# A change to a kernel

A Trainium2 kernel in Tile. Each change is traced through the code before it is run; then its result is given, and at the end why.

## The inputs

The reference program's inputs, by name, type and shape:

~~~text
L0_attn_x: float32 [1, 1024, 256]
L0_attn_Wq: float32 [256, 2048]
L0_attn_Wk: float32 [256, 512]
L0_attn_Wv: float32 [256, 512]
L0_attn_Wo: float32 [2048, 256]
L0_attn_lam: float32 [16]
L0_ffn_gate_w: float32 [704, 256]
L0_ffn_up_w: float32 [704, 256]
L0_ffn_down_w: float32 [256, 704]
L0_ffn_gate_s: float32 [704]
L0_ffn_up_s: float32 [704]
L0_ffn_down_s: float32 [256]
L1_attn_Wq: float32 [256, 2048]
L1_attn_Wk: float32 [256, 2048]
L1_attn_Wv: float32 [256, 2048]
L1_attn_conv_q: float32 [2048, 4]
L1_attn_conv_k: float32 [2048, 4]
L1_attn_conv_v: float32 [2048, 4]
L1_attn_A_log: float32 [1, 1, 16, 1]
L1_attn_Wfa: float32 [256, 128]
L1_attn_Wfb: float32 [128, 2048]
L1_attn_dt_bias: float32 [2048]
L1_attn_Wb: float32 [256, 16]
L1_attn_Wga: float32 [256, 128]
L1_attn_Wgb: float32 [128, 2048]
L1_attn_norm_w: float32 [128]
L1_attn_Wo: float32 [2048, 256]
L1_ffn_lut: float32 [16]
L1_ffn_gate_idx: int32 [688, 256]
L1_ffn_up_idx: int32 [688, 256]
L1_ffn_down_idx: int32 [256, 688]
~~~

## The kernel

This version passes the check below. Parts that the changes do not touch are left out, as marked.

~~~python
from contextlib import ExitStack
import ml_dtypes
import numpy as np
import concourse.bass as bass
import concourse.tile as tile
from concourse import mybir
from concourse._compat import with_exitstack
F32 = mybir.dt.float32
I32 = mybir.dt.int32
BF16 = mybir.dt.bfloat16
AF = mybir.ActivationFunctionType
ALU = mybir.AluOpType
AX = mybir.AxisListType
PSUM = bass.MemoryType.PSUM
P = 128
T = 1024
D = 256
NT = T // P
KC = D // P
PAD = 64
HD = 128
NH = 16
NKV = 4
SUB = 64
I0 = 704
I1 = 688
NI = 6
NLUT = 16
LN_EPS = 1e-5
LEVELS = (1, 2, 4, 8, 16, 32, 64)
NL = len(LEVELS)
HG = 4
BLK = 16
NG = NH // HG
NEG = -1e30
C_GS, C_US, C_DTB, C_CQ = 0, NI, 2 * NI, 2 * NI + NH
C_CK, C_CV = C_CQ + 4 * NH, C_CQ + 8 * NH
N_PP = C_CQ + 12 * NH
B_ALOG, B_LUT, B_NW, B_DS = 0, NH, NH + NLUT, NH + NLUT + HD
N_BC = B_DS + D
K_ID, K_M = 0, P
K_T = P + NL * 64
N_K = K_T + 64
def halves(ap, n):
    return ap.rearrange("p (s two l) -> p s two l", two=2, l=n)
@with_exitstack
def macaron_kernel(ctx, tc, out, a):
    nc = tc.nc
    cpool = ctx.enter_context(tc.tile_pool(name="const", bufs=1))
    xtp = ctx.enter_context(tc.tile_pool(name="xnT", bufs=1))
    x = cpool.tile([P, NT, D], F32, name="x")
# ... lines 52 to 54 left out
    kon = cpool.tile([P, N_K], F32, name="kon")
    nc.sync.dma_start(out=kon, in_=a["konst"])
    pp = cpool.tile([P, N_PP], F32, name="pp")
    nc.sync.dma_start(out=pp, in_=a["perpart"])
    bc = cpool.tile([P, N_BC], F32, name="bc")
    nc.sync.dma_start(out=bc, in_=a["bcast"].partition_broadcast(P))
    ident = kon[:, K_ID : K_ID + P]
    ones = cpool.tile([P, 1], F32, name="ones")
    nc.vector.memset(ones, 1.0)
    w1g = cpool.tile([P, KC, I1], F32, name="w1g")
    w1u = cpool.tile([P, KC, I1], F32, name="w1u")
    w1d = cpool.tile([P, NI, D], F32, name="w1d")
    xnT = xtp.tile([P, KC, PAD + T], F32, name="xnT")
    nc.gpsimd.memset(xnT[:, :, 0:PAD], 0.0)
    def stage_pools(stack):
        pool = lambda name, bufs, **kw: stack.enter_context(
            tc.tile_pool(name=name, bufs=bufs, reuse_waits="tile", **kw)
        )
        return dict(
            ln=pool("ln", 4),
            lnp=pool("lnp", 2, space=PSUM),
            ffh=pool("ffh", 2),
            ffs=pool("ffs", 3),
            ffp=pool("ffp", 2, space=PSUM),
            ffo=pool("ffo", 2, space=PSUM),
        )
    def layernorm(pools, hf):
        lp = pools["ln"]
        mv = lp.tile([P, 4, 2], F32, name="mv")
        for i in range(4):
            st = lp.tile([P, 6], F32, name="st")
            nc.vector.bn_stats(st, x[:, 4 * hf + i, :])
            nc.vector.bn_aggr(mv[:, i, :], st)
        sd = lp.tile([P, 4], F32, name="sd")
        nc.vector.tensor_scalar_add(sd, mv[:, :, 1], LN_EPS)
        nc.scalar.activation(sd, sd, AF.Sqrt)
        rs = lp.tile([P, 4], F32, name="rs")
        nc.vector.reciprocal(rs, sd)
        for i in range(4):
            n = 4 * hf + i
            xn = lp.tile([P, D], F32, name="xn")
# ... lines 96 to 98 left out
            pt = pools["lnp"].tile([P, KC, P], F32, name="pt")
# ... lines 100 to 102 left out
    def ffn(pools, hf, wg, wu, wd, inter, scaled):
        cols = slice(PAD + hf * 512, PAD + (hf + 1) * 512)
        hT = pools["ffh"].tile([P, NI, 512], F32, name="hT")
        for ic in range(NI):
            n = min(P, inter - ic * P)
            cs = slice(ic * P, ic * P + n)
            pg = pools["ffp"].tile([P, 512], F32, name="pg")
            pu = pools["ffp"].tile([P, 512], F32, name="pu")
# ... lines 111 to 115 left out
            sg = pools["ffs"].tile([P, 512], F32, name="sg")
# ... lines 117 to 132 left out
        for i in range(4):
            t = 4 * hf + i
            po = pools["ffo"].tile([P, D], F32, name="po")
# ... lines 136 to 145 left out
    def lut_weights(pool):
        for src, dst in (("gate_idx", w1g), ("up_idx", w1u), ("down_idx", w1d)):
            for c in range(dst.shape[1]):
                for c0 in range(0, dst.shape[2], 512):
                    n = min(512, dst.shape[2] - c0)
                    ix = pool.tile([P, n], I32, name="ix", tag="ix", bufs=2)
                    nc.sync.dma_start(out=ix, in_=a[src][c * P : (c + 1) * P, c0 : c0 + n])
                    acc = dst[:, c, c0 : c0 + n]
                    for k in range(NLUT):
                        lk = bc[:, B_LUT + k : B_LUT + k + 1]
                        to = acc if k == 0 else pool.tile([P, n], F32, name="eq", tag="eq", bufs=3)
# ... lines 157 to 160 left out
    lut = iter(())
    def lut_steps(columns):
        while columns > 0:
            got = next(lut, None)
            if got is None:
                return
            columns -= got
    def attention(wpool):
        win = wpool["win"]
        with tc.tile_pool(name="aqk", reuse_waits="tile", bufs=2) as qp, tc.tile_pool(name="av", reuse_waits="tile", bufs=1
        ) as vp, tc.tile_pool(name="as", reuse_waits="tile", bufs=2) as sp, tc.tile_pool(name="asm", reuse_waits="tile", bufs=4
        ) as small, tc.tile_pool(name="ap", reuse_waits="tile", bufs=2, space=PSUM
        ) as pj, tc.tile_pool(name="asc", reuse_waits="tile", bufs=2, space=PSUM) as psc, tc.tile_pool(name="aout", reuse_waits="tile", bufs=1, space=PSUM
        ) as pao:
            v = vp.tile([P, 2 * NT, NKV * HD], F32, name="v")
            nc.gpsimd.memset(v[0:64, 0, :], 0.0)
            for n in range(NT):
                pv = pj.tile([P, 512], F32, name="pv", tag="pj")
# ... lines 179 to 190 left out
            def rope(dst, w, hcol, hf):
                pr = pj.tile([P, 512], F32, name="pr", tag="pj")
# ... lines 193 to 201 left out
                rot = sp.tile([P, 512], F32, name="rot")
# ... lines 203 to 207 left out
            for g in range(NKV):
                kT = qp.tile([P, PAD + T], F32, name="kT")
                nc.gpsimd.memset(kT[:, 0:PAD], 0.0)
                qTs = []
                for hf in range(2):
                    qT = qp.tile([P, 2, NT, 2, 64], F32, name="qT", bufs=3)
# ... lines 214 to 224 left out
                for n in range(NT):
                    ps = psc.tile([P, 2, 4, P], F32, name="ps")
# ... lines 227 to 248 left out
                    nm = small.tile([P, 8], F32, name="nm")
                    nc.vector.tensor_reduce(nm, ps.rearrange("p s b k -> p (s b) k"), AX.X, ALU.max)
                    nc.vector.tensor_scalar_mul(nm, nm, -(SUB**-0.5))
                    e = sp.tile([P, 2, 4, P], F32, name="e")
                    z = small.tile([P, 2, 4], F32, name="z")
# ... lines 254 to 263 left out
                    lw = small.tile([P, 4], F32, name="lw")
# ... lines 265 to 268 left out
                    d = sp.tile([P, 4, P], F32, name="d")
                    dz = small.tile([P, 4], F32, name="dz")
# ... lines 271 to 282 left out
                    pd = pj.tile([P, 2, 2, P], F32, name="pd", tag="pj")
                    for j in range(4):
                        nc.tensor.transpose(pd[:, j % 2, j // 2, :], d[:, j, :], ident)
                    dT = sp.tile([P, 2, 2, P], F32, name="dT")
                    nc.scalar.copy(dT, pd)
                    pa = pao.tile([P, HG, 2, 64], F32, name="pa")
# ... lines 289 to 296 left out
                    oT = sp.tile([P, HG, P], F32, name="oT")
                    nc.scalar.copy(oT, pa.rearrange("p h r t -> p h (r t)"))
                    po = pao.tile([P, D], F32, name="po")
# ... lines 300 to 309 left out
    with tc.tile_pool(name="w0", bufs=1, side="right") as w0p:
        w0g = w0p.tile([P, KC, I0], F32, name="w0g")
        w0u = w0p.tile([P, KC, I0], F32, name="w0u")
        w0d = w0p.tile([P, NI, D], F32, name="w0d")
# ... lines 314 to 319 left out
        last = I0 - (NI - 1) * P
        nc.sync.dma_start(out=w0d[:last, NI - 1, :], in_=a["down_w"][(NI - 1) * P :, :])
        with tc.tile_pool(name="wa", bufs=1) as wap, tc.tile_pool(
            name="lut", reuse_waits="tile", bufs=1
        ) as lutp:
            wa = {}
            for n, src, wd in (("wv", "aWv", 512), ("wk", "aWk", 512), ("wq", "aWq", 2048)):
                wa[n] = wap.tile([P, KC, wd], F32, name=n)
                nc.sync.dma_start(out=wa[n], in_=a[src].rearrange("(c p) i -> p c i", p=P))
            wa["wo"] = wap.tile([P, NH, D], F32, name="wo")
            nc.sync.dma_start(out=wa["wo"], in_=a["aWo"].rearrange("(h p) d -> p h d", p=P))
            for n in ("cos", "sin"):
                wa[n] = wap.tile([P, T], F32, name=n)
                nc.sync.dma_start(out=wa[n], in_=a[n])
            wa["win"] = wap.tile([P, 2, 512], BF16, name="win")
            nc.sync.dma_start(out=wa["win"], in_=a["win"])
            wa["idb"] = wap.tile([P, P], BF16, name="idb")
            nc.sync.dma_start(out=wa["idb"], in_=a["idb"])
            wa["lam"] = wap.tile([P, NH // 2], F32, name="lam")
# ... lines 339 to 360 left out
        kdw = ctx.enter_context(tc.tile_pool(name="kdw", reuse_waits="tile", bufs=1))
        first = group_weights(nc, kdw, a, 0)
# ... lines 363 to 376 left out
    with ExitStack() as st:
# ... lines 378 to 380 left out
        for hf in range(2):
            ffn(pools, hf, w1g, w1u, w1d, I1, False)
            for n in range(4 * hf, 4 * hf + 4):
                nc.sync.dma_start(out=xo[:, n, :], in_=x[:, n, :])
def right(ap, n):
    return halves(ap, n)[:, :, 1, :]
def left(ap, n):
    return halves(ap, n)[:, :, 0, :]
def group_weights(nc, pool, a, g):
    cs = slice(g * HG * HD, (g + 1) * HG * HD)
    w = {}
    for nm, src in (("k", "dWk"), ("q", "dWq"), ("v", "dWv")):
        w[nm] = pool.tile([P, KC, HG * HD], F32, name=f"w{nm}", bufs=1)
        nc.sync.dma_start(out=w[nm], in_=a[src][:, cs].rearrange("(c p) i -> p c i", p=P))
    for nm, src in (("fb", "dWfb"), ("gb", "dWgb")):
        w[nm] = pool.tile([P, HG * HD], F32, name=f"w{nm}", bufs=1)
        nc.sync.dma_start(out=w[nm], in_=a[src][:, cs])
    w["o"] = pool.tile([P, HG, D], F32, name="wdo", bufs=2)
    nc.sync.dma_start(out=w["o"], in_=a["dWo"][cs, :].rearrange("(h p) d -> p h d", p=P))
    return w
def delta_rule(tc, a, x, xnT, pp, bc, kon, ones, kdw, first):
    nc = tc.nc
    ident = kon[:, K_ID : K_ID + P]
    def over(ap, n):
        return ap.unsqueeze(2).to_broadcast([P, ap.shape[1], n])
    def heads(ap):
        return ap.unsqueeze(1).to_broadcast([P, HG, ap.shape[1]])
    with ExitStack() as ctx:
        cst = ctx.enter_context(tc.tile_pool(name="dc", reuse_waits="tile", bufs=1))
        dram = ctx.enter_context(tc.tile_pool(name="dram", bufs=2, space=bass.MemoryType.DRAM))
        pj = ctx.enter_context(tc.tile_pool(name="dpj", reuse_waits="tile", bufs=2, space=PSUM))
        pmm = ctx.enter_context(tc.tile_pool(name="dpm", reuse_waits="tile", bufs=2, space=PSUM))
        piv = ctx.enter_context(tc.tile_pool(name="dpi", reuse_waits="tile", bufs=2, space=PSUM))
        pst = ctx.enter_context(tc.tile_pool(name="dps", reuse_waits="tile", bufs=2, space=PSUM))
        narrow = ExitStack()
        nar = narrow.enter_context(tc.tile_pool(name="dnar", reuse_waits="tile", bufs=1))
        wfa = nar.tile([P, KC, HD], F32, name="wfa")
        wga = nar.tile([P, KC, HD], F32, name="wga")
        wb = nar.tile([P, KC, NH], F32, name="wb")
        for w, src in ((wfa, "dWfa"), (wga, "dWga"), (wb, "dWb")):
            nc.sync.dma_start(out=w, in_=a[src].rearrange("(c p) i -> p c i", p=P))
        faT = cst.tile([P, T], F32, name="faT")
        gaT = cst.tile([P, T], F32, name="gaT")
        for w, dst in ((wfa, faT), (wga, gaT)):
            for hf in range(2):
                ps = pj.tile([P, 512], F32, name="ps", tag="pj")
# ... lines 427 to 435 left out
        beta = cst.tile([P, NT, NH], F32, name="beta")
        pb = pj.tile([P, NT, NH], F32, name="pb", tag="pj")
# ... lines 438 to 447 left out
        nea = cst.tile([P, NH], F32, name="nea")
# ... lines 449 to 451 left out
        pre = ctx.enter_context(tc.tile_pool(name="dpre", reuse_waits="tile", bufs=2))
        lev = ctx.enter_context(tc.tile_pool(name="dlev", reuse_waits="tile", bufs=2))
        fin = ctx.enter_context(tc.tile_pool(name="dfin", reuse_waits="tile", bufs=2))
        small = ctx.enter_context(tc.tile_pool(name="dsm", reuse_waits="tile", bufs=4))
        blk = ctx.enter_context(tc.tile_pool(name="dblk", reuse_waits="tile", bufs=1))
        turns = []
        for i in range(3):
            turn = {}
            for nm in ("mt16", "mt32"):
                turn[nm] = cst.tile([P, HG, P], F32, name=f"{nm}_{i}")
                nc.gpsimd.memset(turn[nm], 0.0)
            for nm in ("z", "zt"):
                turn[nm] = dram.tile([HG, P, P], F32, name=f"{nm}_{i}", bufs=1)
                nc.sync.dma_start(out=turn[nm].rearrange("h r s -> r h s"), in_=turn["mt16"])
            turns.append(turn)
        vbs = []
        for i in range(2):
            vb = cst.tile([64, 272], F32, name=f"vb{i}")
            nc.gpsimd.memset(vb, 0.0)
            nc.gpsimd.memset(vb[:, 0:256:17], 1.0)
            vbs.append(vb)
        half = cst.tile([P, 8], F32, name="half")
        nc.gpsimd.memset(half, 0.5)
        mhalf = cst.tile([P, HG], F32, name="mhalf")
        nc.gpsimd.memset(mhalf, -0.5)
        def prepare(g, w, pr):
            t0 = pr * 2 * P
            got = {}
            for nm, ccol in (("k", C_CK), ("q", C_CQ), ("v", C_CV)):
                y = pre.tile([P, 2, HG, P], F32, name=nm, bufs={"v": 1, "q": 2, "k": 3}[nm])
                for h in range(HG):
                    ps = pj.tile([P, 512], F32, name="ps", tag="pj")
                    for c in range(KC):
                        nc.tensor.matmul(
                            ps[:, 0 : 2 * P + 3],
                            lhsT=w[nm][:, c, h * HD : (h + 1) * HD],
                            rhs=xnT[:, c, PAD + t0 - 3 : PAD + t0 + 2 * P],
                            start=(c == 0),
# ... lines 490 to 492 left out
                    for i in range(4):
                        col = ccol + (g * HG + h) * 4 + i
                        xi = ps[:, i : i + 2 * P].rearrange("p (c t) -> p c t", t=P)
                        if i == 0:
                            nc.scalar.mul(yh, xi, pp[:, col : col + 1])
                        else:
                            nc.vector.scalar_tensor_tensor(
                                yh, xi, pp[:, col : col + 1], yh, ALU.mult, ALU.add
                            )
                yf = y.rearrange("p c h t -> p (c h t)")
                nc.scalar.activation(yf, yf, AF.Silu)
                got[nm] = y
            pss = pj.tile([P, 2, 2, HG], F32, name="pss", tag="pj")
            for i, nm in enumerate("kq"):
                sq = pre.tile([P, 2, HG, P], F32, name="sq", tag="tmp", bufs=1)
                nc.gpsimd.tensor_mul(sq, got[nm], got[nm])
                for c in range(2):
                    for h in range(HG):
                        nc.tensor.matmul(
                            pss[:, i, c, h : h + 1], lhsT=sq[:, c, h, :], rhs=ones, start=True, stop=True
                        )
            ss = small.tile([P, 2, 2, HG], F32, name="ss")
            nc.vector.tensor_scalar_add(ss, pss, 1e-6)
            cf = small.tile([P, 2, HG], F32, name="cf")
            nc.vector.reciprocal(cf, ss[:, 0])
            nc.vector.tensor_mul(cf, cf, beta[:, 2 * pr : 2 * pr + 2, g * HG : (g + 1) * HG])
            kn = small.tile([P, 2, HG], F32, name="kn")
            nc.gpsimd.tensor_tensor(kn, ss[:, 0], half.rearrange("p (c h) -> p c h", c=2), ALU.pow)
            qe = small.tile([P, 2, HG], F32, name="qe")
            nc.vector.tensor_scalar_mul(qe, ss[:, 1], 1e-6 * HD)
            vs = []
            for c in range(2):
                ptv = pj.tile([P, HG, P], F32, name="ptv", tag="pj")
                for h in range(HG):
                    nc.tensor.transpose(ptv[:, h, :], got["v"][:, c, h, :], ident)
                vt = pre.tile([P, HG, P], F32, name="vt", bufs=4)
                nc.vector.tensor_mul(vt, ptv, over(kn[:, c], P))
                vs.append(vt)
            y = pre.tile([P, 2, HG, P], F32, name="gy", tag="tmp", bufs=1)
            for h in range(HG):
                if h % 2 == 0:
                    pg = pj.tile([P, 2, 2 * P], F32, name="pg", tag="pj")
                nc.tensor.matmul(
                    pg[:, h % 2, :],
                    lhsT=w["fb"][:, h * HD : (h + 1) * HD],
                    rhs=faT[:, t0 : t0 + 2 * P],
                    start=True,
                    stop=True,
                )
                hd = C_DTB + g * HG + h
# ... lines 543 to 548 left out
            e = pre.tile([P, 2, HG, P], F32, name="ge", bufs=1)
# ... lines 550 to 558 left out
            gates = []
            for c in range(2):
                n = 2 * pr + c
                pgo = pj.tile([P, HG, P], F32, name="pgo", tag="pj")
                nc.tensor.matmul(
                    pgo.rearrange("p h t -> p (h t)"),
                    lhsT=gaT[:, n * P : (n + 1) * P],
                    rhs=w["gb"],
                    start=True,
                    stop=True,
                )
                sg = pre.tile([P, HG, P], F32, name="sg", bufs=4)
                nc.scalar.activation(sg, pgo, AF.Sigmoid)
                nc.gpsimd.tensor_mul(sg, sg, heads(bc[:, B_NW : B_NW + HD]))
                gates.append(sg)
            return [
                dict(
                    n=2 * pr + c,
                    w=w,
                    k=got["k"][:, c],
                    q=got["q"][:, c],
                    vs=vs[c],
                    d=e[:, c],
                    cf=cf[:, c],
                    qe=qe[:, c],
                    sg=gates[c],
                )
                for c in range(2)
            ]
        def triangle(u):
            k, q, d = u["k"], u["q"], u["d"]
            flat = lambda t: t.rearrange("p h t -> p (h t)")
            pq = pmm.tile([P, HG, P], F32, name="pq", tag="pm")
            for h in range(HG):
                nc.tensor.matmul(pq[:, h, :], lhsT=k[:, h, :], rhs=q[:, h, :], start=True, stop=True)
            qk = lev.tile([P, HG, P], F32, name="qk", bufs=3)
            nc.vector.tensor_mul(qk, pq, heads(ident))
            kq = lev.tile([P, 2, HG, P], F32, name="kq", bufs=3)
            nc.vector.tensor_mul(kq[:, 0], k, d)
            nc.gpsimd.tensor_mul(kq[:, 1], q, d)
            ml = lev.tile([P, HG, P], F32, name="ml")
            nc.gpsimd.tensor_mul(ml, heads(ident), over(u["cf"], P))
            mt64 = lev.tile([P, HG, 64], F32, name="mt64", bufs=3)
            d = flat(d)
            for i, n in enumerate(LEVELS):
                runs = 64 // n
                pm = pmm.tile([P, HG, 2, 64], F32, name="pm", tag="pm")
                for h in range(HG):
                    nc.tensor.matmul(
                        pm[:, h].rearrange("p b (s l) -> p b s l", l=n),
                        lhsT=k[:, h, :],
                        rhs=kq[:, :, h, :].rearrange("p b (s two l) -> p b s two l", two=2, l=n)[
                            :, :, :, 1, :
                        ],
                        start=True,
                        stop=True,
                    )
                dl, dr = (d.rearrange("p (s two) -> p s two", two=2)[:, :, j] for j in range(2))
                kqr = kq.rearrange("p b h (s two l) -> p b (h s) two l", two=2, l=n)[:, :, :, 1, :]
                nc.vector.tensor_mul(
                    kqr,
                    kqr,
                    dl.unsqueeze(1).unsqueeze(3).to_broadcast([P, 2, HG * runs, n]),
                )
                kl = left(flat(k), n)
                nc.gpsimd.tensor_mul(kl, kl, dr.unsqueeze(2).to_broadcast([P, HG * runs, n]))
                d2 = lev.tile([P, HG * runs], F32, name=f"d{i}", bufs=4 if n == 64 else 2)
                nc.gpsimd.tensor_mul(d2, dl, dr)
                d = d2
                if n == 64:
                    nc.scalar.copy(mt64[0:64], pm[0:64, :, 0, :])
                    nc.scalar.copy(qk[0:64, :, 64:128], pm[0:64, :, 1, :])
                    continue
                mask = kon[:, K_M + i * 64 : K_M + (i + 1) * 64]
                mask4 = heads(mask).rearrange("p h (s l) -> p h s l", l=n)
                pred4 = heads(mask.bitcast(I32)).rearrange("p h (s l) -> p h s l", l=n)
                dst = lambda t: t.rearrange("p h (s two l) -> p h s two l", two=2, l=n)[:, :, :, 1, :]
                src = lambda b: pm[:, :, b, :].rearrange("p h (s l) -> p h s l", l=n)
                if n < BLK:
                    nc.vector.copy_predicated(dst(ml), pred4, src(0))
                else:
                    nc.vector.tensor_mul(dst(u["turn"][f"mt{n}"]), src(0), mask4)
                nc.vector.copy_predicated(dst(qk), pred4, src(1))
            u.update(qk=qk, kt=kq[:, 0], qt=kq[:, 1], d=d, ml=ml, mt64=mt64)
        def blocks(ap):
            return bass.AP(
                tensor=ap.tensor, offset=ap.offset, ap=[[BLK * (P + 1), P // BLK], [P, BLK], [1, BLK]]
            )
        def solve(us, vb):
            xb = blk.tile([64, 272], F32, name="xb")
            for c, u in enumerate(us):
                dm = dram.tile([HG, P, P], F32, name="dm")
                nc.sync.dma_start(out=dm.rearrange("h r s -> r h s"), in_=u["ml"])
                for h in range(HG):
                    q0 = 32 * c + 8 * h
                    nc.sync.dma_start(
                        out=xb[q0 : q0 + 8, 0:256].rearrange("b (i j) -> b i j", j=BLK),
                        in_=blocks(dm[h]),
                    )
            mat = lambda t: t[:, 0:256].rearrange("p (r c) -> p r c", c=BLK)
            two = lambda t: t.rearrange("p (a x) -> p a x", a=2)[:, :, 0:128].rearrange(
                "p a (r c) -> p a r c", c=BLK
            )
            diag = xb[:, 0:256:17]
            nb = blk.tile([64, 272], F32, name="nb")
            nc.vector.scalar_tensor_tensor(
                mat(nb), mat(xb), -1.0, diag.unsqueeze(1).to_broadcast([64, BLK, BLK]), ALU.mult, ALU.mult
            )
            tmp = blk.tile([64, 512], F32, name="tmp")
            v2, n2 = two(vb), two(nb)
            nc.vector.tensor_copy(v2[:, :, 1, 0:1], n2[:, :, 0, 1:2])
            for i in range(2, 8):
                t = tmp[:, 0 : 2 * i * i].rearrange("p (a j r) -> p a j r", a=2, j=i)
                nc.vector.tensor_mul(
                    t,
                    v2[:, :, 0:i, 0:i].rearrange("p a r j -> p a j r"),
                    n2[:, :, 0:i, i].unsqueeze(2).to_broadcast([64, 2, i, i]),
                )
                nc.vector.tensor_reduce(v2[:, :, i, 0:i], t, AX.X, ALU.add)
            vm, nm = mat(vb), mat(nb)
            t = tmp.rearrange("p (s j r) -> p s j r", s=8, j=8)
            low = blk.tile([64, 8, 8], F32, name="low")
            nc.vector.tensor_mul(
                t,
                nm[:, 0:8, 8:16].rearrange("p r s -> p s r").unsqueeze(2).to_broadcast([64, 8, 8, 8]),
                vm[:, 0:8, 0:8].rearrange("p r j -> p j r").unsqueeze(1).to_broadcast([64, 8, 8, 8]),
            )
            nc.vector.tensor_reduce(low, t, AX.X, ALU.add)
            nc.vector.tensor_mul(
                t,
                vm[:, 8:16, 8:16].unsqueeze(2).to_broadcast([64, 8, 8, 8]),
                low.rearrange("p r j -> p j r").unsqueeze(1).to_broadcast([64, 8, 8, 8]),
            )
            nc.vector.tensor_reduce(vm[:, 8:16, 0:8], t, AX.X, ALU.add)
            zb = blk.tile([64, BLK, BLK], F32, name="zb")
            nc.vector.tensor_mul(zb, vm, diag.unsqueeze(1).to_broadcast([64, BLK, BLK]))
            ztb = blk.tile([64, BLK, BLK], F32, name="ztb")
            nc.gpsimd.tensor_mul(
                ztb, vm.rearrange("p i j -> p j i"), diag.unsqueeze(2).to_broadcast([64, BLK, BLK])
            )
            for c, u in enumerate(us):
                for got, to in ((zb, "z"), (ztb, "zt")):
                    full = u["turn"][to]
                    for h in range(HG):
                        q0 = 32 * c + 8 * h
                        nc.sync.dma_start(out=blocks(full[h]), in_=got[q0 : q0 + 8])
                    u[to] = lev.tile([P, HG, P], F32, name=to, bufs=3)
                    nc.sync.dma_start(out=u[to], in_=full.rearrange("h r s -> r h s"))
        def invert(u):
            turn, z, zt = u["turn"], u["z"], u["zt"]
            for n in (16, 32):
                mt = turn[f"mt{n}"]
                pmz = piv.tile([P, HG, P], F32, name="pmz", tag="pi")
                for h in range(HG):
                    nc.tensor.matmul(pmz[:, h, :], lhsT=mt[:, h, :], rhs=z[:, h, :], start=True, stop=True)
                mz = lev.tile([P, HG, P], F32, name="mz")
                nc.scalar.mul(mz, pmz, -1.0)
                dz = piv.tile([P, 2, HG, 64], F32, name="dz", tag="pi")
                for h in range(HG):
                    nc.tensor.matmul(
                        dz[:, 0, h, :].rearrange("p (s l) -> p s l", l=n),
                        lhsT=zt[:, h, :],
                        rhs=left(mz[:, h, :], n),
                        start=True,
                        stop=True,
                    )
                    nc.tensor.matmul(
                        dz[:, 1, h, :].rearrange("p (s l) -> p s l", l=n),
                        lhsT=mz[:, h, :],
                        rhs=right(zt[:, h, :], n),
                        start=True,
                        stop=True,
                    )
                if n == 16:
                    i = LEVELS.index(n)
                    runs4 = lambda ap: ap.rearrange("p h (s l) -> p h s l", l=n)
                    side = lambda t, j: t.rearrange("p h (s two l) -> p h s two l", two=2, l=n)[:, :, :, j, :]
                    pred = lambda c0: runs4(heads(kon[:, c0 : c0 + 64].bitcast(I32)))
                    nc.vector.copy_predicated(side(z, 0), pred(K_T), runs4(dz[:, 0]))
                    nc.vector.copy_predicated(side(zt, 1), pred(K_M + i * 64), runs4(dz[:, 1]))
                else:
                    for j in range(2):
                        lo, hi, c = slice(64 * j, 64 * j + 32), slice(64 * j + 32, 64 * j + 64), slice(32 * j, 32 * j + 32)
                        nc.scalar.copy(z[hi, :, lo], dz[hi, 0, :, c])
                        nc.scalar.copy(zt[lo, :, hi], dz[lo, 1, :, c])
            lo, hi = slice(0, 64), slice(64, 128)
            pmz = piv.tile([P, HG, 64], F32, name="pmz6", tag="pi")
            for h in range(HG):
                nc.tensor.matmul(
                    pmz[hi, h, :], lhsT=u["mt64"][lo, h, :], rhs=z[lo, h, lo], start=True, stop=True
                )
            mz = lev.tile([P, HG, 64], F32, name="mz6", bufs=1)
            nc.scalar.mul(mz[hi], pmz[hi], -1.0)
            dz = piv.tile([P, HG, 64], F32, name="dz6", tag="pi")
            for h in range(HG):
                nc.tensor.matmul(
                    dz[lo, h, :], lhsT=mz[hi, h, :], rhs=zt[hi, h, hi], start=True, stop=True
                )
            nc.scalar.copy(zt[lo, :, hi], dz[lo])
        def advance(u, s):
            qk, kt, qt, ks, d = (u[i] for i in ("qk", "kt", "qt", "k", "d"))
            zt = u["zt"]
            r = vs = u["vs"]
            if s is not None:
                ps = pst.tile([P, HG, P], F32, name="psr", tag="ps")
                for h in range(HG):
                    nc.tensor.matmul(ps[:, h, :], lhsT=kt[:, h, :], rhs=s[:, h, :], start=True, stop=True)
                r = fin.tile([P, HG, P], F32, name="r", bufs=1)
                nc.vector.tensor_sub(r, vs, ps)
            pw = pst.tile([P, HG, P], F32, name="pw", tag="ps")
            for h in range(HG):
                nc.tensor.matmul(pw[:, h, :], lhsT=zt[:, h, :], rhs=r[:, h, :], start=True, stop=True)
            wt = fin.tile([P, HG, P], F32, name="wt")
            nc.scalar.copy(wt, pw)
            new = None
            if u["n"] < NT - 1:
                pk = pst.tile([P, HG, P], F32, name="pk", tag="ps")
                for h in range(HG):
                    nc.tensor.transpose(pk[:, h, :], ks[:, h, :], ident)
                kst = fin.tile([P, HG, P], F32, name="kst", bufs=1)
                nc.scalar.copy(kst, pk)
                pn = pst.tile([P, HG, P], F32, name="pn", tag="ps")
                for h in range(HG):
                    nc.tensor.matmul(pn[:, h, :], lhsT=kst[:, h, :], rhs=wt[:, h, :], start=True, stop=True)
                new = fin.tile([P, HG, P], F32, name="s")
                if s is None:
                    nc.vector.tensor_copy(new, pn)
                else:
                    nc.gpsimd.tensor_mul(new, s, over(d, P))
                    nc.vector.tensor_add(new, new, pn)
            po = pst.tile([P, HG, P], F32, name="pso", tag="ps")
            for h in range(HG):
                if s is not None:
                    nc.tensor.matmul(po[:, h, :], lhsT=qt[:, h, :], rhs=s[:, h, :], start=True, stop=False)
                nc.tensor.matmul(
                    po[:, h, :], lhsT=qk[:, h, :], rhs=wt[:, h, :], start=s is None, stop=True
                )
            o = fin.tile([P, HG, P], F32, name="o")
            nc.scalar.copy(o, po)
            return o, new
        def emit(u, o):
            n = u["n"]
            sq = fin.tile([P, HG, P], F32, name="osq", bufs=1)
            nc.gpsimd.tensor_mul(sq, o, o)
            m = small.tile([P, HG], F32, name="om")
            nc.vector.tensor_reduce(m, sq, AX.X, ALU.add)
            nc.vector.scalar_tensor_tensor(m, m, 1.0 / HD, u["qe"], ALU.mult, ALU.add)
            nc.gpsimd.tensor_tensor(m, m, mhalf, ALU.pow)
            nc.gpsimd.tensor_mul(o, o, over(m, P))
            nc.vector.tensor_mul(o, o, u["sg"])
            pt = pst.tile([P, HG, P], F32, name="pto", tag="ps")
            for h in range(HG):
                nc.tensor.transpose(pt[:, h, :], o[:, h, :], ident)
            oT = fin.tile([P, HG, P], F32, name="oT", bufs=1)
            nc.scalar.copy(oT, pt)
            px = pst.tile([P, D], F32, name="px", tag="ps")
            for h in range(HG):
                nc.tensor.matmul(
                    px, lhsT=oT[:, h, :], rhs=u["w"]["o"][:, h, :], start=(h == 0), stop=(h == HG - 1)
                )
            nc.vector.tensor_add(x[:, n, :], x[:, n, :], px)
        pairs = [(g, pr) for g in range(NG) for pr in range(NT // 2)]
        w, ahead, s = first, [], None
        for i in range(len(pairs) + 1):
            now, ahead = ahead, []
            if i < len(pairs):
                g, pr = pairs[i]
                if g and pr == 0:
                    w = group_weights(nc, kdw, a, g)
                ahead = prepare(g, w, pr)
            for c in range(2):
                if ahead:
                    ahead[c]["turn"] = turns[(2 * i + c) % 3]
                    triangle(ahead[c])
                if now:
                    u = now[c]
                    if u["n"] == 0:
                        s = None
                    invert(u)
                    o, s = advance(u, s)
                    emit(u, o)
            if ahead:
                solve(ahead, vbs[i % 2])
def constants():
    k = np.zeros((P, N_K), np.float32)
    k[:, K_ID : K_ID + P] = np.eye(P)
    p = np.arange(P)
    for i, n in enumerate(LEVELS):
        right = p[(p // n) % 2 == 1]
        left = (p // n) % 2 == 0
        same = (p[:, None] // (2 * n)) == (right[None, :] // (2 * n))
        k[:, K_M + i * 64 : K_M + (i + 1) * 64] = same & left[:, None]
        if n == BLK:
            same = (p[:, None] // (2 * n)) == (p[left][None, :] // (2 * n))
            k[:, K_T : K_T + 64] = same & ~left[:, None]
    row, col = (p % 64)[:, None], p[None, :]
    seen = (col <= row + 64) & (col >= row + 1)
    later = np.where(seen, 0.0, NEG)
    first = np.where(seen & (col >= 64), 0.0, NEG)
    win = np.stack([np.concatenate([first, later] * 2, 1), np.concatenate([later] * 4, 1)], 1)
    inv = (1.0 / np.float32(10000.0) ** (np.arange(0, HD, 2, dtype=np.float32) / HD)).astype(np.float32)
    ang = (np.arange(T, dtype=np.float32)[:, None] * inv[None, :]).astype(np.float32)
    cos, sin = np.cos(ang.astype(np.float64)), np.sin(ang.astype(np.float64))
    cos = np.concatenate([cos, cos], 1).T
    sin = np.concatenate([sin, -sin], 1).T
    bf16 = ml_dtypes.bfloat16
    return k, cos.astype(np.float32), sin.astype(np.float32), win.astype(bf16), np.eye(P).astype(bf16)
def kernel(**inputs):
    import concourse.bacc as bacc
    from concourse.bass_utils import run_bass_kernel_spmd
    v = {k: np.asarray(w) for k, w in inputs.items()}
    def rows(w, n):
        w = np.concatenate([w, np.zeros((n * P - len(w), *w.shape[1:]), w.dtype)])
        return np.ascontiguousarray(np.swapaxes(w.reshape(n, P, *w.shape[1:]), 0, 1)).reshape(P, -1)
# ... lines 873 to 919 left out
    for name, w in arrays.items():
        w = np.ascontiguousarray(w)
        maps[f"in_{name}"] = w
        aps[name] = nc.dram_tensor(
            f"in_{name}", w.shape, mybir.dt.from_np(w.dtype), kind="ExternalInput"
        ).ap()
    out = nc.dram_tensor("out_0", (T, D), F32, kind="ExternalOutput").ap()
# ... lines 927 to 931 left out
~~~

## The check

Each version is built for the chip and then run in the instruction-level simulator with its race detector on. The run must end, and the outputs must be finite and agree with the reference within bounds. A version can fail by a data race, a semaphore race, a deadlock, NaN or inf, wrong values, a read of memory that it has not written, or a refusal by the build. The simulator fills memory that was never written with NaN and refuses most reads of bytes that still belong to an earlier tile. Tile gives a tile its slot at its first write; tiles of one tag take their slots in the order in which the code first writes them, while other ready work may be reordered; a deadlock over slots is found when the kernel is built.

## Change 1, to the kernel above

~~~diff
--- before.py
+++ after.py
@@ -455,7 +455,7 @@
         small = ctx.enter_context(tc.tile_pool(name="dsm", reuse_waits="tile", bufs=4))
         blk = ctx.enter_context(tc.tile_pool(name="dblk", reuse_waits="tile", bufs=1))
         turns = []
-        for i in range(3):
+        for i in range(2):
             turn = {}
             for nm in ("mt16", "mt32"):
                 turn[nm] = cst.tile([P, HG, P], F32, name=f"{nm}_{i}")
@@ -474,11 +474,12 @@
         nc.gpsimd.memset(half, 0.5)
         mhalf = cst.tile([P, HG], F32, name="mhalf")
         nc.gpsimd.memset(mhalf, -0.5)
-        def prepare(g, w, pr):
+        def prepare(us):
+            g, pr, w = us[0]["g"], us[0]["n"] // 2, us[0]["w"]
             t0 = pr * 2 * P
             got = {}
             for nm, ccol in (("k", C_CK), ("q", C_CQ), ("v", C_CV)):
-                y = pre.tile([P, 2, HG, P], F32, name=nm, bufs={"v": 1, "q": 2, "k": 3}[nm])
+                y = pre.tile([P, 2, HG, P], F32, name=nm, bufs={"v": 1, "q": 2, "k": 2}[nm])
                 for h in range(HG):
                     ps = pj.tile([P, 512], F32, name="ps", tag="pj")
                     for c in range(KC):
@@ -499,9 +500,13 @@
                             nc.vector.scalar_tensor_tensor(
                                 yh, xi, pp[:, col : col + 1], yh, ALU.mult, ALU.add
                             )
+                    yield
                 yf = y.rearrange("p c h t -> p (c h t)")
                 nc.scalar.activation(yf, yf, AF.Silu)
                 got[nm] = y
+                for c in range(2):
+                    us[c][nm] = y[:, c]
+                yield
             pss = pj.tile([P, 2, 2, HG], F32, name="pss", tag="pj")
             for i, nm in enumerate("kq"):
                 sq = pre.tile([P, 2, HG, P], F32, name="sq", tag="tmp", bufs=1)
@@ -511,6 +516,7 @@
                         nc.tensor.matmul(
                             pss[:, i, c, h : h + 1], lhsT=sq[:, c, h, :], rhs=ones, start=True, stop=True
                         )
+                yield
             ss = small.tile([P, 2, 2, HG], F32, name="ss")
             nc.vector.tensor_scalar_add(ss, pss, 1e-6)
             cf = small.tile([P, 2, HG], F32, name="cf")
@@ -520,14 +526,15 @@
             nc.gpsimd.tensor_tensor(kn, ss[:, 0], half.rearrange("p (c h) -> p c h", c=2), ALU.pow)
             qe = small.tile([P, 2, HG], F32, name="qe")
             nc.vector.tensor_scalar_mul(qe, ss[:, 1], 1e-6 * HD)
-            vs = []
             for c in range(2):
+                us[c].update(cf=cf[:, c], qe=qe[:, c])
                 ptv = pj.tile([P, HG, P], F32, name="ptv", tag="pj")
                 for h in range(HG):
                     nc.tensor.transpose(ptv[:, h, :], got["v"][:, c, h, :], ident)
                 vt = pre.tile([P, HG, P], F32, name="vt", bufs=4)
                 nc.vector.tensor_mul(vt, ptv, over(kn[:, c], P))
-                vs.append(vt)
+                us[c]["vs"] = vt
+                yield
             y = pre.tile([P, 2, HG, P], F32, name="gy", tag="tmp", bufs=1)
             for h in range(HG):
                 if h % 2 == 0:
@@ -546,6 +553,7 @@
                     AF.Identity,
                     bias=pp[:, hd : hd + 1],
                 )
+                yield
             e = pre.tile([P, 2, HG, P], F32, name="ge", bufs=1)
             ef, yf = (t.rearrange("p c h t -> p (c h t)") for t in (e, y))
             nc.scalar.activation(ef, yf, AF.Abs)
@@ -556,7 +564,9 @@
                 nc.scalar.activation(
                     e[:, :, h, :], y[:, :, h, :], AF.Exp, scale=nea[:, g * HG + h : g * HG + h + 1]
                 )
-            gates = []
+            for c in range(2):
+                us[c]["d"] = e[:, c]
+            yield
             for c in range(2):
                 n = 2 * pr + c
                 pgo = pj.tile([P, HG, P], F32, name="pgo", tag="pj")
@@ -570,36 +580,25 @@
                 sg = pre.tile([P, HG, P], F32, name="sg", bufs=4)
                 nc.scalar.activation(sg, pgo, AF.Sigmoid)
                 nc.gpsimd.tensor_mul(sg, sg, heads(bc[:, B_NW : B_NW + HD]))
-                gates.append(sg)
-            return [
-                dict(
-                    n=2 * pr + c,
-                    w=w,
-                    k=got["k"][:, c],
-                    q=got["q"][:, c],
-                    vs=vs[c],
-                    d=e[:, c],
-                    cf=cf[:, c],
-                    qe=qe[:, c],
-                    sg=gates[c],
-                )
-                for c in range(2)
-            ]
+                us[c]["sg"] = sg
+                yield
         def triangle(u):
             k, q, d = u["k"], u["q"], u["d"]
             flat = lambda t: t.rearrange("p h t -> p (h t)")
             pq = pmm.tile([P, HG, P], F32, name="pq", tag="pm")
             for h in range(HG):
                 nc.tensor.matmul(pq[:, h, :], lhsT=k[:, h, :], rhs=q[:, h, :], start=True, stop=True)
-            qk = lev.tile([P, HG, P], F32, name="qk", bufs=3)
+            qk = lev.tile([P, HG, P], F32, name="qk", bufs=4)
             nc.vector.tensor_mul(qk, pq, heads(ident))
-            kq = lev.tile([P, 2, HG, P], F32, name="kq", bufs=3)
+            kq = lev.tile([P, 2, HG, P], F32, name="kq", bufs=4)
             nc.vector.tensor_mul(kq[:, 0], k, d)
             nc.gpsimd.tensor_mul(kq[:, 1], q, d)
             ml = lev.tile([P, HG, P], F32, name="ml")
             nc.gpsimd.tensor_mul(ml, heads(ident), over(u["cf"], P))
-            mt64 = lev.tile([P, HG, 64], F32, name="mt64", bufs=3)
+            mt64 = lev.tile([P, HG, 64], F32, name="mt64", bufs=2)
+            u.update(qk=qk, kt=kq[:, 0], qt=kq[:, 1], ml=ml, mt64=mt64)
             d = flat(d)
+            yield
             for i, n in enumerate(LEVELS):
                 runs = 64 // n
                 pm = pmm.tile([P, HG, 2, 64], F32, name="pm", tag="pm")
@@ -628,6 +627,8 @@
                 if n == 64:
                     nc.scalar.copy(mt64[0:64], pm[0:64, :, 0, :])
                     nc.scalar.copy(qk[0:64, :, 64:128], pm[0:64, :, 1, :])
+                    u["d"] = d
+                    yield
                     continue
                 mask = kon[:, K_M + i * 64 : K_M + (i + 1) * 64]
                 mask4 = heads(mask).rearrange("p h (s l) -> p h s l", l=n)
@@ -639,7 +640,7 @@
                 else:
                     nc.vector.tensor_mul(dst(u["turn"][f"mt{n}"]), src(0), mask4)
                 nc.vector.copy_predicated(dst(qk), pred4, src(1))
-            u.update(qk=qk, kt=kq[:, 0], qt=kq[:, 1], d=d, ml=ml, mt64=mt64)
+                yield
         def blocks(ap):
             return bass.AP(
                 tensor=ap.tensor, offset=ap.offset, ap=[[BLK * (P + 1), P // BLK], [P, BLK], [1, BLK]]
@@ -655,6 +656,7 @@
                         out=xb[q0 : q0 + 8, 0:256].rearrange("b (i j) -> b i j", j=BLK),
                         in_=blocks(dm[h]),
                     )
+            yield
             mat = lambda t: t[:, 0:256].rearrange("p (r c) -> p r c", c=BLK)
             two = lambda t: t.rearrange("p (a x) -> p a x", a=2)[:, :, 0:128].rearrange(
                 "p a (r c) -> p a r c", c=BLK
@@ -664,6 +666,7 @@
             nc.vector.scalar_tensor_tensor(
                 mat(nb), mat(xb), -1.0, diag.unsqueeze(1).to_broadcast([64, BLK, BLK]), ALU.mult, ALU.mult
             )
+            yield
             tmp = blk.tile([64, 512], F32, name="tmp")
             v2, n2 = two(vb), two(nb)
             nc.vector.tensor_copy(v2[:, :, 1, 0:1], n2[:, :, 0, 1:2])
@@ -675,6 +678,7 @@
                     n2[:, :, 0:i, i].unsqueeze(2).to_broadcast([64, 2, i, i]),
                 )
                 nc.vector.tensor_reduce(v2[:, :, i, 0:i], t, AX.X, ALU.add)
+                yield
             vm, nm = mat(vb), mat(nb)
             t = tmp.rearrange("p (s j r) -> p s j r", s=8, j=8)
             low = blk.tile([64, 8, 8], F32, name="low")
@@ -684,12 +688,14 @@
                 vm[:, 0:8, 0:8].rearrange("p r j -> p j r").unsqueeze(1).to_broadcast([64, 8, 8, 8]),
             )
             nc.vector.tensor_reduce(low, t, AX.X, ALU.add)
+            yield
             nc.vector.tensor_mul(
                 t,
                 vm[:, 8:16, 8:16].unsqueeze(2).to_broadcast([64, 8, 8, 8]),
                 low.rearrange("p r j -> p j r").unsqueeze(1).to_broadcast([64, 8, 8, 8]),
             )
             nc.vector.tensor_reduce(vm[:, 8:16, 0:8], t, AX.X, ALU.add)
+            yield
             zb = blk.tile([64, BLK, BLK], F32, name="zb")
             nc.vector.tensor_mul(zb, vm, diag.unsqueeze(1).to_broadcast([64, BLK, BLK]))
             ztb = blk.tile([64, BLK, BLK], F32, name="ztb")
@@ -702,8 +708,9 @@
                     for h in range(HG):
                         q0 = 32 * c + 8 * h
                         nc.sync.dma_start(out=blocks(full[h]), in_=got[q0 : q0 + 8])
-                    u[to] = lev.tile([P, HG, P], F32, name=to, bufs=3)
+                    u[to] = lev.tile([P, HG, P], F32, name=to, bufs=2)
                     nc.sync.dma_start(out=u[to], in_=full.rearrange("h r s -> r h s"))
+            yield
         def invert(u):
             turn, z, zt = u["turn"], u["z"], u["zt"]
             for n in (16, 32):
@@ -713,6 +720,7 @@
                     nc.tensor.matmul(pmz[:, h, :], lhsT=mt[:, h, :], rhs=z[:, h, :], start=True, stop=True)
                 mz = lev.tile([P, HG, P], F32, name="mz")
                 nc.scalar.mul(mz, pmz, -1.0)
+                yield
                 dz = piv.tile([P, 2, HG, 64], F32, name="dz", tag="pi")
                 for h in range(HG):
                     nc.tensor.matmul(
@@ -741,6 +749,7 @@
                         lo, hi, c = slice(64 * j, 64 * j + 32), slice(64 * j + 32, 64 * j + 64), slice(32 * j, 32 * j + 32)
                         nc.scalar.copy(z[hi, :, lo], dz[hi, 0, :, c])
                         nc.scalar.copy(zt[lo, :, hi], dz[lo, 1, :, c])
+                yield
             lo, hi = slice(0, 64), slice(64, 128)
             pmz = piv.tile([P, HG, 64], F32, name="pmz6", tag="pi")
             for h in range(HG):
@@ -749,13 +758,17 @@
                 )
             mz = lev.tile([P, HG, 64], F32, name="mz6", bufs=1)
             nc.scalar.mul(mz[hi], pmz[hi], -1.0)
+            yield
             dz = piv.tile([P, HG, 64], F32, name="dz6", tag="pi")
             for h in range(HG):
                 nc.tensor.matmul(
                     dz[lo, h, :], lhsT=mz[hi, h, :], rhs=zt[hi, h, hi], start=True, stop=True
                 )
             nc.scalar.copy(zt[lo, :, hi], dz[lo])
-        def advance(u, s):
+            yield
+        state = {}
+        def advance(u):
+            s = state["s"] if u["n"] else None
             qk, kt, qt, ks, d = (u[i] for i in ("qk", "kt", "qt", "k", "d"))
             zt = u["zt"]
             r = vs = u["vs"]
@@ -765,18 +778,20 @@
                     nc.tensor.matmul(ps[:, h, :], lhsT=kt[:, h, :], rhs=s[:, h, :], start=True, stop=True)
                 r = fin.tile([P, HG, P], F32, name="r", bufs=1)
                 nc.vector.tensor_sub(r, vs, ps)
-            pw = pst.tile([P, HG, P], F32, name="pw", tag="ps")
-            for h in range(HG):
-                nc.tensor.matmul(pw[:, h, :], lhsT=zt[:, h, :], rhs=r[:, h, :], start=True, stop=True)
-            wt = fin.tile([P, HG, P], F32, name="wt")
-            nc.scalar.copy(wt, pw)
-            new = None
             if u["n"] < NT - 1:
                 pk = pst.tile([P, HG, P], F32, name="pk", tag="ps")
                 for h in range(HG):
                     nc.tensor.transpose(pk[:, h, :], ks[:, h, :], ident)
                 kst = fin.tile([P, HG, P], F32, name="kst", bufs=1)
                 nc.scalar.copy(kst, pk)
+            yield
+            pw = pst.tile([P, HG, P], F32, name="pw", tag="ps")
+            for h in range(HG):
+                nc.tensor.matmul(pw[:, h, :], lhsT=zt[:, h, :], rhs=r[:, h, :], start=True, stop=True)
+            wt = fin.tile([P, HG, P], F32, name="wt")
+            nc.scalar.copy(wt, pw)
+            yield
+            if u["n"] < NT - 1:
                 pn = pst.tile([P, HG, P], F32, name="pn", tag="ps")
                 for h in range(HG):
                     nc.tensor.matmul(pn[:, h, :], lhsT=kst[:, h, :], rhs=wt[:, h, :], start=True, stop=True)
@@ -786,6 +801,8 @@
                 else:
                     nc.gpsimd.tensor_mul(new, s, over(d, P))
                     nc.vector.tensor_add(new, new, pn)
+                state["s"] = new
+                yield
             po = pst.tile([P, HG, P], F32, name="pso", tag="ps")
             for h in range(HG):
                 if s is not None:
@@ -795,9 +812,10 @@
                 )
             o = fin.tile([P, HG, P], F32, name="o")
             nc.scalar.copy(o, po)
-            return o, new
-        def emit(u, o):
-            n = u["n"]
+            u["o"] = o
+            yield
+        def emit(u):
+            n, o = u["n"], u["o"]
             sq = fin.tile([P, HG, P], F32, name="osq", bufs=1)
             nc.gpsimd.tensor_mul(sq, o, o)
             m = small.tile([P, HG], F32, name="om")
@@ -806,39 +824,70 @@
             nc.gpsimd.tensor_tensor(m, m, mhalf, ALU.pow)
             nc.gpsimd.tensor_mul(o, o, over(m, P))
             nc.vector.tensor_mul(o, o, u["sg"])
+            yield
             pt = pst.tile([P, HG, P], F32, name="pto", tag="ps")
             for h in range(HG):
                 nc.tensor.transpose(pt[:, h, :], o[:, h, :], ident)
             oT = fin.tile([P, HG, P], F32, name="oT", bufs=1)
             nc.scalar.copy(oT, pt)
+            yield
             px = pst.tile([P, D], F32, name="px", tag="ps")
             for h in range(HG):
                 nc.tensor.matmul(
                     px, lhsT=oT[:, h, :], rhs=u["w"]["o"][:, h, :], start=(h == 0), stop=(h == HG - 1)
                 )
             nc.vector.tensor_add(x[:, n, :], x[:, n, :], px)
+            yield
+        def weave(*lanes):
+            todo = []
+            for j, lane in enumerate(lanes):
+                total, k = sum(n for n, _ in lane), 0
+                for n, stage in lane:
+                    for i in range(n):
+                        k += 1
+                        todo.append(((k - 0.5) / total, j, stage, i == n - 1))
+            for _, _, stage, last in sorted(todo, key=lambda t: t[:2]):
+                if stage is not None:
+                    for _ in stage:
+                        if not last:
+                            break
+        def step(stage):
+            next(stage)
+            yield
+        def both(stage, us):
+            for _ in zip(*[stage(u) for u in us]):
+                yield
         pairs = [(g, pr) for g in range(NG) for pr in range(NT // 2)]
-        w, ahead, s = first, [], None
+        begin = len(nc.cur_bb.bb.instructions)
+        w, now, solving = first, None, None
         for i in range(len(pairs) + 1):
-            now, ahead = ahead, []
+            ahead = None
             if i < len(pairs):
                 g, pr = pairs[i]
                 if g and pr == 0:
                     w = group_weights(nc, kdw, a, g)
-                ahead = prepare(g, w, pr)
-            for c in range(2):
-                if ahead:
-                    ahead[c]["turn"] = turns[(2 * i + c) % 3]
-                    triangle(ahead[c])
-                if now:
-                    u = now[c]
-                    if u["n"] == 0:
-                        s = None
-                    invert(u)
-                    o, s = advance(u, s)
-                    emit(u, o)
-            if ahead:
-                solve(ahead, vbs[i % 2])
+                ahead = [dict(g=g, n=2 * pr + c, w=w, turn=turns[(2 * i + c) % len(turns)]) for c in range(2)]
+            weave(
+                *([[(22, prepare(ahead))]] if ahead else []),
+                *([[(10, solving), (2, None), (6, both(invert, now))]] if now else []),
+            )
+            chain = [st for u in now for st in ((4, advance(u)), (3, emit(u)))] if now else []
+            solving = solve(ahead, vbs[i % 2]) if ahead else None
+            weave(
+                *([[(9, both(triangle, ahead))], [(6, None), (1, step(solving)), (3, None)]] if ahead else []),
+                *([chain] if chain else []),
+            )
+            now = ahead
+        order = {}
+        for ins in nc.cur_bb.bb.instructions[begin:]:
+            if ins.engine in order:
+                tc.add_manual_dep(
+                    ins,
+                    order[ins.engine],
+                    mybir.DependencyInfo(mybir.DependencyClass.NoSync, mybir.DependencyReason.DATA),
+                    reason="order",
+                )
+            order[ins.engine] = ins.name
 def constants():
     k = np.zeros((P, N_K), np.float32)
     k[:, K_ID : K_ID + P] = np.eye(P)
~~~

### Trace

1. The hunks in order.
 - `turns` goes from 3 to 2: `mt16`/`mt32` in SBUF and DRAM `z`/`zt`.
 - `prepare` becomes a generator that fills `us`; tag `k` goes from 3 to 2 bufs.
 - `triangle` becomes a generator; `qk` and `kq` go from 3 to 4, `mt64` from 3 to 2, and `u["d"]` is set at n=64.
 - `solve` becomes a generator; lev tags `z` and `zt` go from 3 to 2.
 - `invert` becomes a generator; `mz` (2 bufs) and `mz6` (1) keep their counts.
 - `advance` moves `pk`/`kst` ahead of `pw`, with the state in `state`; `emit` reads `u["o"]`.
 - New are `weave`, `step`, `both`, the main loop, and a NoSync chain per engine.

2. Do the step counts finish every generator? `weave` drains a stage at its last step. `prepare` yields 15+2+2+4+1+2 = 26 times, so step 22 runs h=2, h=3, `ge` and the gates. `solve` yields once inside `step(solving)`, then 1+6+1+1+1 = 10, matching `(10, solving)`. `invert` yields 6, matching `(6, both(...))`. `triangle` yields 8 and gets 9. `advance` yields 4, or 3 at n=7, and gets 4; `emit` yields 3 and gets 3. `zip` leaves the c=1 generator at its final yield, where nothing follows. All code is emitted.

3. Is each dict key set before its read? `k`, `q`, `cf`, `d` come from `prepare`, which drains in the first weave, before `triangle` in the second. `solving` ends at lane step 10, setting `u["z"]` and `u["zt"]`; `invert` starts at step 13. `emit` follows `advance` in one lane. For n=0 `advance` takes None, otherwise `state["s"]`, read on its first `next`, after the previous chunk's drain.

4. Could the first part of `solve` read `ml` too soon? `step(solving)` sits at (7-0.5)/10 = 0.65. `triangle` step 5 is level n=8, at 4.5/9 = 0.5; that is the last `copy_predicated(dst(ml), ...)`. Step 6, at 0.611, writes `mt16`, not `ml`. The DMA from `u["ml"]` follows every write in code order, and Tile makes the wait.

5. Two turns: does pair i overwrite what pair i-1 still needs? Index `(2*i+c) % 2` is c. At i=1 the first weave finishes `solve` and `invert` of pair 0, reading `mt16`, `mt32` and DRAM `z`/`zt` of turn c. Only in the second weave does `triangle` of pair 1 write `mt16`. Pair 1's DRAM blocks are written at i=2. At i=16 there is no new pair. The off-diagonal zeros stay zero, since only the same positions are rewritten.

6. Slots carried between iterations. `k` of pair i-1 is last read by the `pk` transposes in iteration i; with pair i that is 2 tiles, and pair i+1 is written after them. `q` ends in `triangle`. `qk` and `kq` hold two for `now` and two for `ahead`: 4. `d6` also has 4, which is enough. `mt64` is written at n=64, after the first weave's `invert`, so 2 serve. `z`/`zt` are written at the end of `solve` and last read in the same iteration, `z` in `invert` and `zt` in `advance`: 2. `vt` and `sg` need 2+2 of 4. `qe` is one tile per pair and needs 2 of 4. `wdo` needs 2 of 2. `ge`, with 1, ends inside `triangle`.

7. Slots inside interleaved stages. `both(triangle)`: each `pm` is consumed in its own step, and `d0`..`d5` hold c=0 and c=1 in 2 slots. `both(invert)`: `mz` c=0 and c=1 are written in step 1 and read in step 2, 2 slots. `pmz`/`dz` are read in the same step as written.

8. `mz6` has `bufs=1`. In invert step 5 the code emits `nc.scalar.mul(mz[hi], pmz[hi], -1.0)` for c=0 and then c=1; the c=0 readers come in step 6. So is there a deadlock? ACT order: mul c0, mul c1, then later work. Mul c1 waits for the `dz6` c=0 matmuls. What does PE issue before them? The invert steps are at 16.5/18 = 0.917 and 17.5/18 = 0.972. In `prepare` only step 21, at 20.5/22 = 0.932, falls between: head h=1 of the gate product. Step 20, at 0.886, opened `pg` with h=0.

9. Follow step 21. Its matmul writes `pg[:, 1, :]` in the tile already held, so no new `pj` slot is asked for. It may wait for the h=0 Identity read in the same bank, but that stands before mul c0 on ACT. The h=1 activation comes after mul c1, and no PE instruction ahead of `dz6` c=0 needs it. Some lines of this section are left out, though the call itself appears as context.

10. `dz6` c=0 also needs a `pi` slot: 2 exist, held by `pmz6` c0 and c1. Mul c0 frees the first. It reads `mz6` c0 and `zt[hi]`, both ready. It completes, `mz6` frees, mul c1 runs, the second `pi` slot frees and `dz6` c=1 follows. The backwards wait has no return edge; the suspected cycle does not form.

11. `advance` with `pst` of 2: `psr` and `pk` are filled, `pw` takes the slot freed by the `tensor_sub`, `pn` that freed by the `kst` copy; `pso` follows. `kst` (1) is written in step 1, read in step 3, and next written by the following chunk. `r` (1) ends at `pw`. `s` alternates over 2; old `s` is last read by `pso`, before the next `new`.

12. `prepare`: `pss` lives alone with no other `pj` tile opened until `ss` reads it. `sq`, `sq`, `gy` share one `tmp` slot in sequence, and `v` (1) ends at the transposes. `solve`'s single `blk` tiles end in the first weave, before the next `xb` in the second.

13. The chain `tc.add_manual_dep(ins, order[ins.engine], ...)` points each instruction at an earlier one on its engine, so all edges run back in code order and cannot form a cycle by themselves. Could it force a slot deadlock? Steps 6 to 12 find only `mz6` asked for before release. Completion waits (for example `dm` written and then read by DMA) still need Tile's own semaphores, because order on one queue does not give completion. A NoSync edge should leave those in place; the printed code does not show how edges on one pair combine.

14. Group change at i=4: `group_weights` writes `wk`, `wq`, `wv`, `wfb`, `wgb` (1 slot each) after `prepare` of pair 3 has emitted its last read.

15. Space per partition: turns -4 KiB, `k` -4, `qk` +2, `kq` +4, `mt64` -1, `z`/`zt` -4, so -7 KiB. PSUM pools are unchanged, and no operand changes engine or memory.

16. Weighing: no certain fault is found. The riskiest place is `mz6` with one slot under `both(invert)`; it closes because only the h=1 gate matmul stands on PE before `nc.tensor.matmul(dz[lo, h, :], lhsT=mz[hi, h, :], ...)`. What remains is a slot deadlock there or trouble from the edges. The forecast is a pass.

Verdict before the run: it passes the check (chance of passing: 76 in 100).

### Result

The version passed the check.

## Why change 1 passed

A near version deadlocked:

~~~text
DeadlockException: Deadlock detected!
Tile qk_4910 (needed by I-4911, InstTensorTensor from kernel.py::592) is waiting for a slot of tag 'qk' (without tag= or offset=, a tile's tag is its name) of pool 'dlev' (bufs=3); all of that tag's slots are held by qk_4382, qk_4395, qk_4897.
If the tiles on a line above must be live at the same time, raise bufs= for their tag or give some of them another tag.
  line 976, in kernel: with tile.TileContext(nc) as tc:
~~~

From that version to this one:

~~~diff
--- before.py
+++ after.py
@@ -456,5 +456,5 @@
         blk = ctx.enter_context(tc.tile_pool(name="dblk", reuse_waits="tile", bufs=1))
         turns = []
-        for i in range(3):
+        for i in range(2):
             turn = {}
             for nm in ("mt16", "mt32"):
@@ -480,5 +480,5 @@
             got = {}
             for nm, ccol in (("k", C_CK), ("q", C_CQ), ("v", C_CV)):
-                y = pre.tile([P, 2, HG, P], F32, name=nm, bufs={"v": 1, "q": 2, "k": 3}[nm])
+                y = pre.tile([P, 2, HG, P], F32, name=nm, bufs={"v": 1, "q": 2, "k": 2}[nm])
                 for h in range(HG):
                     ps = pj.tile([P, 512], F32, name="ps", tag="pj")
@@ -589,12 +589,12 @@
             for h in range(HG):
                 nc.tensor.matmul(pq[:, h, :], lhsT=k[:, h, :], rhs=q[:, h, :], start=True, stop=True)
-            qk = lev.tile([P, HG, P], F32, name="qk", bufs=3)
+            qk = lev.tile([P, HG, P], F32, name="qk", bufs=4)
             nc.vector.tensor_mul(qk, pq, heads(ident))
-            kq = lev.tile([P, 2, HG, P], F32, name="kq", bufs=3)
+            kq = lev.tile([P, 2, HG, P], F32, name="kq", bufs=4)
             nc.vector.tensor_mul(kq[:, 0], k, d)
             nc.gpsimd.tensor_mul(kq[:, 1], q, d)
             ml = lev.tile([P, HG, P], F32, name="ml")
             nc.gpsimd.tensor_mul(ml, heads(ident), over(u["cf"], P))
-            mt64 = lev.tile([P, HG, 64], F32, name="mt64", bufs=4)
+            mt64 = lev.tile([P, HG, 64], F32, name="mt64", bufs=2)
             u.update(qk=qk, kt=kq[:, 0], qt=kq[:, 1], ml=ml, mt64=mt64)
             d = flat(d)
@@ -709,5 +709,5 @@
                         q0 = 32 * c + 8 * h
                         nc.sync.dma_start(out=blocks(full[h]), in_=got[q0 : q0 + 8])
-                    u[to] = lev.tile([P, HG, P], F32, name=to, bufs=3)
+                    u[to] = lev.tile([P, HG, P], F32, name=to, bufs=2)
                     nc.sync.dma_start(out=u[to], in_=full.rearrange("h r s -> r h s"))
             yield
~~~

The easiest place to break is the life of `qk` and `kq`. `advance` of the old pair still reads them in the `pso` matmuls (`kt` also in `psr`). The second weave runs that chain beside `both(triangle, ahead)`. The first triangle step, at 0.5/9, writes `qk` for both new chunks. The first `pso` comes at chain step 4 of 14, at 3.5/14. In code order two old and two new tiles are therefore live, and `bufs=4` gives exactly that.

The near version shows what this prevents. With `bufs=3`, `qk_4910` waits while `qk_4382`, `qk_4395` and `qk_4897` hold the slots. These are likely the old pair's two tiles and the new c=0 tile. The waiting `InstTensorTensor` is likely `nc.vector.tensor_mul(qk, pq, heads(ident))` for c=1. The code's `add_manual_dep` chain pins each engine to code order, so no engine can pass ahead to the old `pso` work that would free a slot. On PE the level-1 `pm` matmuls (position 1.5/9) stand before the `pso` matmuls (3.5/14). They read `kq`, which VectorE writes only after the waiting multiply, so the wait closes on itself. The rule, from the code and the message, is that a tag with fewer slots than tiles live at once in the pinned order deadlocks when the release needs an instruction pinned behind the waiting one. `mz6` has one slot for two such tiles and passes, because its release needs none.

`kq` needed the same raise by the same count, but the message names only `qk`. The smaller counts hold because `mt64`, `z`, `zt` and the turns are last used by the old pair before the new pair writes them, and because `k`, one tile per pair, is live for only two pairs at once.

On a chip. No chip run of this version is shown, and a pass in the simulator leaves that open.

The trace in hindsight. The forecast was right. Step 6 decided it: "`qk` and `kq` hold two for `now` and two for `ahead`: 4" is exactly the count that the near version lacked. The trace ranked `mz6` as the riskiest place. The near version points to `qk` instead, though step 6 had already closed that. The pass settles the doubts about a slot deadlock at `mz6` and about cycles from the NoSync edges. It also clears, for the simulator, the open remark in step 13 on how edges on one pair combine. Step 9 rested partly on left-out lines of `prepare`, as it said.

To carry over. When stages are woven together and each engine is pinned to code order, count for every tag the tiles written before the oldest one's last read in that order, both chunks of both pairs included, and compare with `bufs`. Where the count is larger, check whether the release depends on an instruction pinned behind the waiting one.
